# A change to a kernel

A Trainium2 kernel in raw Bass. Each change is traced through the code before it is run; then its result is given, and at the end why.

## The inputs

The reference program's inputs, by name, type and shape:

~~~text
x: float32 [16, 128, 256]
ctx_512: float32 [16, 128, 128]
itok_BxS2xS_0_7: int32 [16, 128, 128]
L0_attn_Wq: float32 [256, 256]
L0_attn_bq: float32 [256]
L0_attn_Wk: float32 [256, 256]
L0_attn_bk: float32 [256]
L0_attn_Wv: float32 [256, 256]
L0_attn_bv: float32 [256]
L0_attn_Wo: float32 [256, 256]
L0_attn_bo: float32 [256]
L0_xattn_proj_in: float32 [8, 512, 256]
L0_xattn_proj_out: float32 [8, 256, 512]
L0_ffn_weight: float32 [256, 256]
~~~

## The kernel

This version passes the check below. Parts that the changes do not touch are left out, as marked.

~~~python
from contextlib import ExitStack
import concourse.bass as bass
from concourse import mybir
ALU = mybir.AluOpType
ACT = mybir.ActivationFunctionType
AX_X = mybir.AxisListType.X
F32 = mybir.dt.float32
BF16 = mybir.dt.bfloat16
F16 = mybir.dt.float16
I32 = mybir.dt.int32
P = 128
BATCH, SEQ, D = 16, 128, 256
HEADS = 16
DH = D // HEADS
TOPK = 32
EXPERTS, HIDDEN = 8, 512
CD = D // P
CH = HIDDEN // P
UB = 2
UT = UB * SEQ
UNITS = BATCH // UB
HG = P // DH
GROUPS = HEADS // HG
TILES = UB * GROUPS
QB = P // HG
BLOCKS = SEQ // QB
FREE_BLOCKS = TOPK // QB
HALF = BLOCKS // 2
VW = DH + 1
SCALE = DH ** -0.5
EPS = 1e-5
MASKED = -1e30
TAKEN = -3e38
ROUND = 1.5 * 2.0 ** 23
QPOS, QNEG = 7, 8
RING_STEPS = 2 * EXPERTS
STAGED = 2
EXPONENT = 1 << 23
def block_at(j):
    return QB * j * (j + 1) // 2
def prob_at(j):
    return 64 * j if j < HALF else 64 * HALF + P * (j - HALF)
S_COLS = block_at(BLOCKS)
P_COLS = prob_at(BLOCKS)
SEL_FROM = prob_at(FREE_BLOCKS)
ROUNDS = TOPK // 8
STAGES = 2 * ROUNDS - 1
SEL_GROUP = (BLOCKS - FREE_BLOCKS) // 2
SEL_STEPS = 2 * STAGES
def expert_steps():
    steps = [("L1", 0, 0), ("L1", 0, 1)]
    for e in range(1, EXPERTS):
        steps += [("L1", e, 0), ("L2", e - 1, 0), ("L1", e, 1), ("L2", e - 1, 1)]
    return steps + [("L2", EXPERTS - 1, 0), ("L2", EXPERTS - 1, 1)]
SLOTS = 4 * EXPERTS
LAG = 11
PREP_SLOTS = 6
def build_schedule(iteration):
    steps = expert_steps()
    at = [[] for _ in range(SLOTS + 4)]
    def put(slot, engine, name, off, *args):
        at[slot].append((engine, name, off, args))
    for s in range(SLOTS):
        kind, e, i = steps[(s - LAG) % SLOTS]
        put(s, "pe", kind, 1 if s >= LAG else 2, e, i)
        if kind == "L1":
            put(s, "act", "relu", 1 if s >= LAG else 2, e, i)
            put(s, "pool", "h_low", 1 if s >= LAG else 2, e, i)
        kind, e, i = steps[(s - LAG - 2) % SLOTS]
        if kind == "L2":
            put(s, "dve", "gated_sum", 1 if s >= LAG + 2 else 2, e, i)
    for k in range(TILES):
        b = 8 * k
        put(b, "dve", "first_max", 0, k)
        put(b + 1, "act", "exp", 0, k)
        for r in range(STAGES):
            put(b + 1 + r // 2, "dve", "select", 0, k, r)
        put(b + 5, "dve", "keep", 0, k)
        n, s = (k + 1 if k < TILES - 1 else 0), b + 4
        put(s, "pe", "scores", 0 if k < TILES - 1 else -1, n)
        put(s + 1, "act", "copy_scores", 0 if k < TILES - 1 else -1, n)
        off, b = (0, b + 8) if k < TILES - 1 else (1, 0)
        b -= 1 if off == 0 else 0
        for half in range(2):
            put(b + half, "pe", "turn_probs", off, k, half)
            put(b + half, "act", "copy_probs", off, k, half)
        put(b + 3, "pe", "attend", off, k)
        put(b + (5 if off == 0 else 4), "dve", "normalise", off, k)
    put(0, "sp", "load_ctx", 1)
    put(0, "sp", "load_x", 1)
    put(4, "pe", "v", 0)
    put(4, "act", "copy_v", 0)
    put(5, "sp", "load_xt", -1)
    put(3, "pool", "x_plus_bo", 1)
    put(5, "pe", "turn_o", 1)
    put(5, "act", "copy_ot", 1)
    put(6, "pe", "out_proj", 1)
    put(6, "dve", "ln1_stats", 1)
    put(6, "pool", "rstd", 1, 0)
    put(7, "dve", "ln1_apply", 1)
    put(8, "pe", "turn_x1", 1)
    put(8, "act", "x1t_high", 1)
    put(8, "dve", "x1t_low", 1)
    for b in range(UB):
        put(4 + b, "dve", "gate_sums", 1, b)
    put(15, "dve", "gate_scale", 1)
    put(13, "dve", "ln2_stats", 2)
    put(13, "pool", "rstd", 2, 1)
    put(15, "dve", "ln2_apply", 2)
    put(16, "pe", "turn_x2", 2)
    put(16, "act", "x2t_high", 2)
    put(16, "dve", "x2t_low", 2)
    put(17, "pe", "hadamard", 2)
    put(17, "dve", "quantise", 2)
    put(18, "act", "to_q4", 2)
    put(20, "pe", "turn_q4", 2)
    put(20, "act", "copy_q4t", 2)
    put(21, "pe", "ffn", 2)
    put(22, "dve", "ln3_stats", 2)
    put(22, "pool", "rstd", 2, 2)
    put(23, "dve", "ln3_apply", 2)
    put(23, "sp", "store", 2)
    put(19, "pe", "q", -1)
    put(19, "act", "copy_q", -1)
    put(22, "pe", "k", -1)
    put(22, "act", "copy_k", -1)
    for k in range(TILES):
        put(22 + k, "pool", "spread_q", -1, k)
    for e in range(EXPERTS):
        for engine, name, after in (("sp", "load_w", 0), ("act", "w_squares", 0), ("pe", "w_sum", 2),
                                    ("dve", "w_scale", 3), ("act", "w_high", 3), ("dve", "w1_low", 5),
                                    ("pool", "w2_low", 5)):
            it, slot = divmod(PREP_SLOTS * e + after, SLOTS)
            if it == iteration:
                put(slot, engine, name, it, e)
    if iteration == 0:
        put(4, "act", "ffn_abs", 0)
        put(5, "pe", "ffn_sum", 0)
        put(6, "dve", "ffn_ternary", 0)
    return [x for slot in at for x in slot]
SCHEDULE = build_schedule(None)
FIRST_SCHEDULES = {0: build_schedule(0), 1: build_schedule(1)}
FIRST_LOOP, LAST_LOOP = 2, UNITS - 2
ITERATIONS = UNITS + 2
def decoder_layer(nc, x, xt, ctx_w, itok, wqt, bq, wkt, bk, wvt, bv, wot, bo, w1t, w2t, ffnt,
                  c_ident, c_hadamard, c_causal, c_heads, out):
    with ExitStack() as stack:
        def sb(name, shape, dt=F32):
            return stack.enter_context(nc.sbuf_tensor(name, shape, dt))
        def sem(name):
            return stack.enter_context(nc.semaphore(name))
        def bank(name):
            return stack.enter_context(nc.psum_tensor(name, [P, 512], F32))
        wq_sb, wk_sb, wv_sb, wo_sb = (sb(n, [P, CD, D]) for n in ("wq_sb", "wk_sb", "wv_sb", "wo_sb"))
        bq_sb, bk_sb, bv_sb = (sb(n, [P, CD]) for n in ("bq_sb", "bk_sb", "bv_sb"))
        bo_sb = sb("bo_sb", [P, D])
        w1_hi, w1_lo = (sb(n, [P, EXPERTS, CD, HIDDEN], F16) for n in ("w1_hi", "w1_lo"))
        w2_hi, w2_lo = (sb(n, [P, EXPERTS, CH, D], F16) for n in ("w2_hi", "w2_lo"))
        w1_raw = sb("w1_raw", [P, STAGED, CD, HIDDEN])
        w2_raw = sb("w2_raw", [P, STAGED, CH, D])
        w_sq = sb("w_sq", [P, EXPERTS, 2])
        w_ms = sb("w_ms", [P, EXPERTS, 2])
        w_half = sb("w_half", [P, EXPERTS, 2], I32)
        w_pow = sb("w_pow", [P, EXPERTS, 2])
        w_inv = sb("w_inv", [P, EXPERTS, 2])
        w_undo = sb("w_undo", [P, EXPERTS])
        had_sb = sb("had_sb", [P, CD, D])
        had_h = sb("had_h", [P, CD, D], F16)
        ffn_sb = sb("ffn_sb", [P, CD, D])
# ... lines 170 to 180 left out
        kt_sb = sb("kt_sb", [P, GROUPS, UT])
        q_spread = sb("q_spread", [P, TILES, BLOCKS, HG, QB])
        v_sb = sb("v_sb", [P, UB * HEADS, VW])
        s_sb = sb("s_sb", [P, 2, S_COLS])
# ... lines 185 to 201 left out
        rstd = sb("rstd", [P, 3, UB])
# ... lines 203 to 211 left out
        gate = sb("gate", [P, UB, EXPERTS])
        h_raw = sb("h_raw", [P, 2, 2, UT])
        h_hi, h_lo = sb("h_hi", [P, 2, CH, UT], F16), sb("h_lo", [P, 2, CH, UT], F16)
        acc = sb("acc", [P, UB, D])
# ... lines 216 to 225 left out
        ps_z = [bank("ps_z0"), bank("ps_z1")]
        ps_o = [bank("ps_o0"), bank("ps_o1")]
        misc_h = ps_misc[:, :].bitcast(BF16)
        s_const, s_qk, s_vo, s_ffnw = sem("s_const"), sem("s_qk"), sem("s_vo"), sem("s_ffnw")
        w_loaded = [sem(f"w_loaded{i}") for i in range(STAGED)]
        w_squared, w_summed, w_step, w_high_ready, w_low_step, w2_low_ready, w_undo_step, had_cast = (
            sem(n) for n in ("w_squared", "w_summed", "w_step", "w_high_ready", "w_low_step", "w2_low_ready",
                             "w_undo_step", "had_cast"))
        s_xt, s_x, s_ctx, s_store = sem("xt_loaded"), sem("x_loaded"), sem("ctx_loaded"), sem("out_stored")
        zeroed, pool_const, cast_done, ffn_prep, ffn_abs, ffn_sum = (
            sem("zeroed"), sem("pool_const"), sem("cast_done"), sem("ffn_prep"), sem("ffn_abs"), sem("ffn_sum"))
        q_ready, k_ready, v_ready, s_ready, pt_ready, pv_ready = (
            sem(n) for n in ("q_ready", "k_ready", "v_ready", "s_ready", "pt_ready", "pv_ready"))
        ot_ready, y_ready, x1t_ready, l1_done, l2_done = (
            sem(n) for n in ("ot_ready", "y_ready", "x1t_ready", "l1_done", "l2_done"))
        x2t_ready, xh_ready, q4t_ready, f_ready = (
            sem(n) for n in ("x2t_ready", "xh_ready", "q4t_ready", "f_ready"))
        q_copied, k_copied, v_copied, s_copied, pt_copied, ot_copied = (
            sem(n) for n in ("q_copied", "k_copied", "v_copied", "s_copied", "pt_copied", "ot_copied"))
        x1t_high, x2t_high, q4t_copied, relu_done, e_ready, q4_ready = (
            sem(n) for n in ("x1t_high", "x2t_high", "q4t_copied", "relu_done", "e_ready", "q4_ready"))
        x1t_low, x2t_low, w1_low_ready = sem("x1t_low"), sem("x2t_low"), sem("w1_low_ready")
        max_ready, nmax_ready, sel_step, p_ready, rsum_ready, o_ready = (
            sem(n) for n in ("max_ready", "nmax_ready", "sel_step", "p_ready", "rsum_ready", "o_ready"))
        t1_ready, t3_ready, gate_summed, gate_ready, acc_done, x1_ready, x2_ready, out_ready = (
            sem(n) for n in ("t1_ready", "t3_ready", "gate_summed", "gate_ready", "acc_done", "x1_ready",
                             "x2_ready", "out_ready"))
        stat_step = [sem(f"stat_step{i}") for i in range(3)]
        dve_held, pool_held = sem("dve_held"), sem("pool_held")
        quant_step, inv_ready, f_scaled = sem("quant_step"), sem("inv_ready"), sem("f_scaled")
        spread_ready, xb_ready, h_low_done = sem("spread_ready"), sem("xb_ready"), sem("h_low_done")
        eps_added = [sem(f"eps_added{i}") for i in range(3)]
        rstd_ready = [sem(f"rstd_ready{i}") for i in range(3)]
        MISC = {
            "q": (q_copied, 1, lambda k: 1), "k": (k_copied, 1, lambda k: 1), "v": (v_copied, 1, lambda k: 1),
            "attend": (o_ready, TILES, lambda k: k + 1), "turn_o": (ot_copied, 1, lambda k: 1),
            "out_proj": (t1_ready, 1, lambda k: 1), "turn_x1": (x1t_low, 1, lambda k: 1),
            "turn_x2": (x2t_low, 1, lambda k: 1),
            "hadamard": (quant_step, 4, lambda k: 3), "turn_q4": (q4t_copied, 1, lambda k: 1),
            "ffn": (f_scaled, 1, lambda k: 1),
        }
        def walk(engine, step, eng):
            def iteration(u, inside):
                for e, name, off, args in (SCHEDULE if inside else FIRST_SCHEDULES.get(u, SCHEDULE)):
                    if e == engine and (inside or 0 <= u - off < UNITS):
                        step(name, u - off, off, *args)
            for u in range(-1, FIRST_LOOP):
                iteration(u, False)
            with eng.Fori(FIRST_LOOP, LAST_LOOP + 1) as u:
                iteration(u, True)
            for u in range(LAST_LOOP + 1, ITERATIONS):
                iteration(u, False)
        def wait(eng, s, value):
            if not isinstance(value, int) or value > 0:
                eng.wait_ge(s, value)
        block = stack.enter_context(nc.Block())
        @block.sync
        def _(sp):
            def rows(a):
                return a.rearrange("(c p) n -> p c n", p=P)
            def load_xt(v):
                wait(sp, v_ready, v)
                sp.dma_start(xt_sb[:, :, :], rows(xt)[:, :, bass.ds(v * UT, UT)]).then_inc(s_xt, 16)
            def step(name, v, off, *args):
                if name == "load_xt":
                    if not isinstance(v, int) or v > 0:
                        load_xt(v)
                elif name == "load_x":
                    wait(sp, xb_ready, v)
                    sp.dma_start(x_sb[:, :, :], x.rearrange("b s d -> s b d")[:, bass.ds(v * UB, UB), :])\
                        .then_inc(s_x, 16)
                elif name == "load_ctx":
                    wait(sp, gate_summed, UB * v)
                    sp.dma_start(ctx_sb[:, :, :], ctx_w.rearrange("b s k -> s b k")[:, bass.ds(v * UB, UB), :])\
                        .then_inc(s_ctx, 16)
                    sp.dma_start(itok_sb[:, :, :], itok.rearrange("b s k -> s b k")[:, bass.ds(v * UB, UB), :])\
                        .then_inc(s_ctx, 16)
                elif name == "load_w":
                    e, = args
                    wait(sp, w1_low_ready, e - STAGED + 1)
                    wait(sp, w2_low_ready, e - STAGED + 1)
                    sp.dma_start(w1_raw[:, e % STAGED, :, :], rows(w1t[e])).then_inc(w_loaded[e % STAGED], 16)
                    sp.dma_start(w2_raw[:, e % STAGED, :, :], rows(w2t[e])).then_inc(w_loaded[e % STAGED], 16)
                elif name == "store":
                    sp.wait_ge(out_ready, v + 1)
                    sp.dma_start(out.rearrange("b s d -> s b d")[:, bass.ds(v * UB, UB), :], out_sb[:, :, :])\
                        .then_inc(s_store, 16)
# ... lines 313 to 324 left out
            walk("sp", step, sp)
            sp.wait_ge(s_store, 16 * (UNITS + 1))
        CONSTS = 5 * 16
        @block.gpsimd
        def _(pool):
            nc.gpsimd.memset(minus_half[:, :], -0.5)
            nc.gpsimd.memset(ones[:, :], 1.0)
            nc.gpsimd.memset(v_sb[:, :, DH:VW], 1.0)
            nc.gpsimd.memset(pt_sb[:, :, :, :, :], 0.0).then_inc(pool_const, 1)
            pool.wait_ge(s_const, CONSTS)
            def step(name, v, off, *args):
                if name == "spread_q":
                    k, = args
                    b, g = divmod(k, GROUPS)
                    pool.wait_ge(q_copied, v + 1)
                    wait(pool, s_ready, 2 * (TILES * (v - 1) + k) + 2)
                    q_in = qt_sb[:, g, b * SEQ:(b + 1) * SEQ].rearrange("p (j a q) -> p j a q", a=1, q=QB)
                    nc.gpsimd.tensor_tensor(
                        q_spread[:, k, :, :, :], q_in.broadcast_to([P, BLOCKS, HG, QB]),
                        head_mask[:, :].rearrange("p (a h c) -> p a h c", a=1, c=1).broadcast_to([P, BLOCKS, HG, QB]),
                        ALU.mult).then_inc(spread_ready, 1)
                elif name == "x_plus_bo":
                    pool.wait_ge(s_x, 16 * (v + 1))
                    if isinstance(v, int) and v == 0:
                        pool.wait_ge(s_vo, 64)
                    wait(pool, t1_ready, v)
                    for b in range(UB):
                        last = nc.gpsimd.tensor_tensor(xb_sb[:, b, :], x_sb[:, b, :], bo_sb[:, :], ALU.add)
                    last.then_inc(xb_ready, 1)
                elif name == "h_low":
                    e, z = args
                    i = RING_STEPS * v + 2 * e + z
                    pool.wait_ge(relu_done, 2 * i + 2)
                    wait(pool, l2_done, RING_STEPS * v + 2 * e - 2)
                    nc.gpsimd.tensor_tensor(h_lo[:, e % 2, 2 * z:2 * z + 2, :], h_raw[:, z, :, :],
                                            h_hi[:, e % 2, 2 * z:2 * z + 2, :], ALU.subtract)\
                        .then_inc(h_low_done, 1)
                elif name == "w2_low":
                    e, = args
                    raw, hi = w2_raw[:, e % STAGED, :, :], w2_hi[:, e, :, :]
                    pool.wait_ge(w_high_ready, e + 1)
                    nc.gpsimd.tensor_scalar(raw, raw, w_pow[:, e, 1:2], 1.0, ALU.mult, ALU.mult)\
                        .then_inc(w_low_step, 1)
                    pool.wait_ge(w_low_step, e + 1)
                    nc.gpsimd.tensor_tensor(w2_lo[:, e, :, :], raw, hi, ALU.subtract).then_inc(w2_low_ready, 1)
                elif name == "rstd":
                    i, = args
                    pool.wait_ge(stat_step[i], 2 * (v + 1))
                    pool.sem_inc(pool_held, 1)
                    nc.gpsimd.tensor_scalar(var_eps[:, i, :], meanvar[:, i, :, 1], EPS, None, ALU.add)\
                        .then_inc(eps_added[i], 1)
                    pool.wait_ge(eps_added[i], v + 1)
                    nc.gpsimd.tensor_tensor(rstd[:, i, :], var_eps[:, i, :], minus_half[:, :], ALU.pow)\
                        .then_inc(rstd_ready[i], 1)
            walk("pool", step, pool)
        @block.scalar
        def _(act):
            act.wait_ge(s_const, CONSTS)
            act.activation(ident_h[:, :], ident[:, :], ACT.Copy)
            act.activation(causal_h[:, :], causal[:, :], ACT.Copy).then_inc(cast_done, 1)
            def step(name, v, off, *args):
                n = TILES * v + args[0] if name in ("exp", "copy_scores", "copy_probs") else None
                if name == "copy_q" or name == "copy_k":
# ... lines 388 to 390 left out
                    if name == "copy_q":
                        wait(act, spread_ready, TILES * v)
                    for g in range(GROUPS):
                        last = act.activation(dst[:, g, :], ps_misc[:, g * UT:(g + 1) * UT], ACT.Identity,
# ... lines 395 to 400 left out
                elif name == "copy_scores":
                    k, = args
                    wait(act, p_ready, n - 1)
                    act.wait_ge(s_ready, 2 * n + 1)
                    act.activation(s_sb[:, k % 2, block_at(HALF):S_COLS], ps_hi[:, 0:S_COLS - block_at(HALF)],
# ... lines 406 to 409 left out
                elif name == "exp":
                    k, = args
                    act.wait_ge(nmax_ready, n + 1)
                    wait(act, p_ready, n - 1)
                    wait(act, pt_ready, 2 * n - 2)
                    for j in range(BLOCKS):
                        m = QB * (j + 1)
# ... lines 417 to 421 left out
                elif name == "copy_probs":
                    k, half = args
                    rows = P if half else P // 2
                    act.wait_ge(pt_ready, 2 * n + half + 1)
                    wait(act, pv_ready, n - 1)
                    act.activation(
                        pt_sb[0:rows, k % 2, :, HALF * half:HALF * (half + 1), :].rearrange("p h j q -> p j h q"),
# ... lines 429 to 444 left out
                elif name == "relu":
                    e, z = args
                    i = RING_STEPS * v + 2 * e + z
                    act.wait_ge(l1_done, i + 1)
                    wait(act, l2_done, RING_STEPS * v + 2 * e - 2)
                    act.activation(h_hi[:, e % 2, 2 * z:2 * z + 2, :],
                                   ps_z[z][:, :].rearrange("p (c t) -> p c t", c=2), ACT.Relu)\
                        .then_inc(relu_done, 1)
                    wait(act, h_low_done, i - 1)
                    act.activation(h_raw[:, z, :, :],
                                   ps_z[z][:, :].rearrange("p (c t) -> p c t", c=2), ACT.Relu)\
# ... lines 456 to 467 left out
                elif name == "w_high":
                    e, = args
                    act.wait_ge(w_step, 3 * (e + 1))
                    act.activation(w1_hi[:, e, :, :], w1_raw[:, e % STAGED, :, :], ACT.Copy,
                                   scale=w_pow[:, e, 0:1])
# ... lines 473 to 483 left out
        def _(pe):
            misc_before = [None]
            def take_misc(name, v, off, k=0):
                if misc_before[0] is not None:
                    s, per_unit, count, v0, off0, k0 = misc_before[0]
                    if not isinstance(v, int) and isinstance(v0, int):
                        v0 = v + (off - off0 - 1)
                    elif isinstance(v, int) and not isinstance(v0, int):
                        v0 = LAST_LOOP - off0
                    pe.wait_ge(s, v0 * per_unit + count(k0))
                misc_before[0] = (*MISC[name], v, off, k)
            def project(w, ready):
                for g in range(GROUPS):
                    for c in range(CD):
                        last = pe.matmul(ps_misc[:, g * UT:(g + 1) * UT], w[:, c, g * P:(g + 1) * P],
                                         xt_sb[:, c, :], start=c == 0, stop=c == CD - 1)
                last.then_inc(ready, 1)
            def rows_by(lhs_parts, rhs, ready):
                terms = [(lhs, c) for c in range(CD) for lhs in lhs_parts]
                for b in range(UB):
                    for n, (lhs, c) in enumerate(terms):
                        last = pe.matmul(ps_misc[:, b * D:(b + 1) * D], lhs[:, c, b * SEQ:(b + 1) * SEQ],
                                         rhs[:, c, :], start=n == 0, stop=n == len(terms) - 1)
                last.then_inc(ready, 1)
            def turn(src, idn, ready, dst):
                for c in range(CD):
                    for b in range(UB):
                        last = pe.transpose(dst[:, c * UT + b * SEQ:c * UT + (b + 1) * SEQ],
                                            src[:, b, c * P:(c + 1) * P], idn[:, :])
                last.then_inc(ready, 1)
            def step(name, v, off, *args):
# ... lines 515 to 531 left out
                elif name == "scores":
# ... lines 533 to 539 left out
                    for half, ps in ((1, ps_hi), (0, ps_lo)):
                        wait(pe, s_copied, 2 * n - half)
                        base, end = block_at(HALF * half), block_at(HALF * (half + 1))
                        pe.matmul(ps[:, 0:end - base], ident_h[:, :], causal_h[:, base:end], start=True, stop=True,
# ... lines 544 to 551 left out
                elif name == "turn_probs":
                    k, half = args
                    n = TILES * v + k
                    pe.wait_ge(p_ready, n + 1)
                    wait(pe, pt_copied, 2 * n + half)
                    for i in range(HALF):
                        at = prob_at(HALF * half + i)
                        last = pe.transpose(ps_pt[:, i * P:(i + 1) * P], p_sb[:, k % 2, at:at + P], ident[:, :])
                    last.then_inc(pt_ready, 1)
                elif name == "attend":
                    k, = args
                    n = TILES * v + k
                    b, g = divmod(k, GROUPS)
                    pe.wait_ge(pt_copied, 2 * n + 2)
                    pe.wait_ge(v_copied, v + 1)
# ... lines 567 to 569 left out
                    last.then_inc(pv_ready, 1)
                elif name == "turn_o":
                    pe.wait_ge(o_ready, TILES * (v + 1))
                    turn(o_sb, ident, ot_ready, ps_misc)
                elif name == "out_proj":
                    pe.wait_ge(ot_copied, v + 1)
                    rows_by([ot_sb], wo_sb, y_ready)
                elif name == "turn_x1":
                    pe.wait_ge(x1_ready, v + 1)
                    turn(x1, ident, x1t_ready, ps_misc)
                elif name == "L1":
                    e, z = args
                    i = RING_STEPS * v + 2 * e + z
                    if e == 0 and z == 0:
                        pe.wait_ge(x1t_low, v + 1)
                    if off == 2 or isinstance(v, int):
                        pe.wait_ge(w1_low_ready, e + 1)
                    wait(pe, relu_done, 2 * i - 2)
                    for d in range(2):
                        at = (2 * z + d) * P
                        terms = [(w, x, c) for c in range(CD) for w, x in ((w1_lo, x1t_hi), (w1_hi, x1t_lo),
                                                                           (w1_hi, x1t_hi))]
                        for n, (w, x, c) in enumerate(terms):
                            last = pe.matmul(ps_z[z][:, d * UT:(d + 1) * UT], w[:, e, c, at:at + P], x[:, c, :],
                                             start=n == 0, stop=n == len(terms) - 1)
                    last.then_inc(l1_done, 1)
                elif name == "L2":
                    e, b = args
                    i = RING_STEPS * v + 2 * e + b
                    if off == 2 or isinstance(v, int):
                        pe.wait_ge(w2_low_ready, e + 1)
                    pe.wait_ge(h_low_done, RING_STEPS * v + 2 * e + 2)
                    wait(pe, acc_done, i - 1)
                    if isinstance(v, int) and v == 0 and e == 0:
                        pe.wait_ge(*((w_step, 3 * EXPERTS - 2), (ffn_prep, 1))[b])
                    terms = [(h, w, c) for c in range(CH) for h, w in ((h_lo, w2_hi), (h_hi, w2_lo), (h_hi, w2_hi))]
                    for n, (h, w, c) in enumerate(terms):
                        last = pe.matmul(ps_o[b][:, 0:D], h[:, e % 2, c, b * SEQ:(b + 1) * SEQ], w[:, e, c, :],
                                         start=n == 0, stop=n == len(terms) - 1)
                    last.then_inc(l2_done, 1)
                elif name == "w_sum":
                    e, = args
                    pe.wait_ge(w_squared, e + 1)
                    wait(pe, w_step, 3 * e - 2)
                    pe.matmul(ps_o[0][:, 0:2], ones[:, :], w_sq[:, e, :], start=True, stop=True)\
                        .then_inc(w_summed, 1)
                elif name == "turn_x2":
                    pe.wait_ge(x2_ready, v + 1)
                    turn(x2, ident, x2t_ready, ps_misc)
                elif name == "hadamard":
                    pe.wait_ge(x2t_low, v + 1)
                    pe.wait_ge(had_cast, 1)
                    rows_by([x2t_lo, x2t_hi], had_h, xh_ready)
                elif name == "turn_q4":
                    pe.wait_ge(q4_ready, v + 1)
                    turn(q4, ident_h, q4t_ready, misc_h)
                elif name == "ffn":
                    pe.wait_ge(q4t_copied, v + 1)
                    pe.wait_ge(ffn_prep, 3)
                    rows_by([q4t], tern_sb, f_ready)
            pe.wait_ge(s_qk, 32)
            walk("pe", step, pe)
        @block.vector
        def _(dve):
            V = nc.vector
            def layernorm_stats(i, src, v):
                for b in range(UB):
                    last = V.bn_stats(stats[:, i, b, :], src[:, b, :])
                last.then_inc(stat_step[i], 1)
                dve.wait_ge(stat_step[i], 2 * v + 1)
                dve.sem_inc(dve_held, 1)
                for b in range(UB):
                    last = V.bn_aggr(meanvar[:, i, b, :], stats[:, i, b, :])
                last.then_inc(stat_step[i], 1)
            def layernorm_apply(i, dst, src, v, ready):
                dve.wait_ge(rstd_ready[i], v + 1)
                for b in range(UB):
                    last = V.tensor_scalar(dst[:, b, :], src[:, b, :], meanvar[:, i, b, 0:1], rstd[:, i, b:b + 1],
                                           ALU.subtract, ALU.mult)
                last.then_inc(ready, 1)
            def step(name, v, off, *args):
                if name == "first_max":
                    k, = args
                    n = TILES * v + k
                    dve.wait_ge(s_copied, 2 * n + 2)
                    wait(dve, e_ready, n - 1)
                    dve.sem_inc(dve_held, 1)
                    for j in range(BLOCKS):
# ... lines 658 to 662 left out
                elif name == "select":
                    k, r = args
                    n = TILES * v + k
                    if r == 0:
                        wait(dve, p_ready, n)
                    for i, j in enumerate(range(FREE_BLOCKS, BLOCKS)):
                        m = QB * (j + 1)
# ... lines 670 to 683 left out
                elif name == "keep":
# ... lines 685 to 687 left out
                    dve.wait_ge(sel_step, SEL_STEPS * (n + 1))
                    wait(dve, pt_ready, 2 * n - 2)
                    V.scalar_tensor_tensor(p_sb[:, k % 2, SEL_FROM:P_COLS], taken[:, SEL_FROM:P_COLS], TAKEN,
                                           e_sb[:, k % 2, SEL_FROM:P_COLS], ALU.is_equal, ALU.mult)\
                        .then_inc(p_ready, 1)
                elif name == "normalise":
# ... lines 694 to 696 left out
                    dve.wait_ge(pv_ready, n + 1)
                    wait(dve, ot_ready, v)
                    pv = ps_misc[:, 0:HG * VW].rearrange("p (h c) -> p h c", c=VW)
                    V.reciprocal(rsum[:, :], pv[:, :, DH]).then_inc(rsum_ready, 1)
# ... lines 701 to 722 left out
                elif name == "gate_scale":
                    dve.wait_ge(gate_summed, UB * (v + 1))
                    dve.wait_ge(w_undo_step, 2)
                    wait(dve, acc_done, RING_STEPS * v)
                    undo = w_undo[:, :].rearrange("p (b e) -> p b e", b=1).broadcast_to([P, UB, EXPERTS])
                    V.tensor_tensor(gate[:, :, :], gate_raw[:, :, :], undo, ALU.mult).then_inc(gate_ready, 1)
                elif name in ("x1t_low", "x2t_low"):
                    high, hi, lo, done = ((x1t_high, x1t_hi, x1t_lo, x1t_low) if name == "x1t_low"
# ... lines 731 to 734 left out
                elif name == "ffn_ternary":
                    dve.wait_ge(ffn_sum, 1)
                    V.tensor_scalar(wscale[:, :], ps_o[1][:, 0:D], 1.0 / D, 1e-5, ALU.mult, ALU.max)\
                        .then_inc(ffn_prep, 1)
                    dve.wait_ge(ffn_prep, 1)
                    for c in range(CD):
                        V.scalar_tensor_tensor(tmp_a[:, c, :], wscale[:, :], 0.5, ffn_sb[:, c, :], ALU.mult,
                                               ALU.is_lt)
                        last = V.scalar_tensor_tensor(tmp_b[:, c, :], wscale[:, :], -0.5, ffn_sb[:, c, :], ALU.mult,
                                                      ALU.is_gt)
                    last.then_inc(ffn_prep, 1)
                    dve.wait_ge(ffn_prep, 2)
                    V.tensor_tensor(tern_sb[:, :, :], tmp_a[:, :, :], tmp_b[:, :, :], ALU.subtract)\
                        .then_inc(ffn_prep, 1)
                elif name == "w1_low":
                    e, = args
                    dve.wait_ge(w_high_ready, e + 1)
                    for c in range(CD):
                        last = V.scalar_tensor_tensor(w1_lo[:, e, c, :], w1_raw[:, e % STAGED, c, :],
                                                      w_pow[:, e, 0:1], w1_hi[:, e, c, :], ALU.mult, ALU.subtract)
                    last.then_inc(w1_low_ready, 1)
                elif name == "w_scale":
                    e, = args
                    dve.wait_ge(w_summed, e + 1)
                    V.tensor_scalar(w_ms[:, e, :], ps_o[0][:, 0:2], 1.0 / (HIDDEN * D), 1e-36, ALU.mult, ALU.max)\
                        .then_inc(w_step, 1)
                    dve.wait_ge(w_step, 3 * e + 1)
                    V.tensor_scalar(w_half[:, e, :], w_ms[:, e, :].bitcast(I32), 24, None, ALU.logical_shift_right)\
                        .then_inc(w_step, 1)
                    dve.wait_ge(w_step, 3 * e + 2)
                    V.tensor_scalar(w_pow[:, e, :].bitcast(I32), w_half[:, e, :], -float(EXPONENT),
                                    190.0 * EXPONENT, ALU.mult, ALU.add).then_inc(w_step, 1)
                    if e == EXPERTS - 1:
                        dve.wait_ge(w_step, 3 * EXPERTS)
                        V.tensor_scalar(w_inv[:, :, :].bitcast(I32), w_pow[:, :, :].bitcast(I32), -1.0,
                                        254.0 * EXPONENT, ALU.mult, ALU.add).then_inc(w_undo_step, 1)
                        dve.wait_ge(w_undo_step, 1)
                        V.tensor_tensor(w_undo[:, :], w_inv[:, :, 0], w_inv[:, :, 1], ALU.mult)\
                            .then_inc(w_undo_step, 1)
                elif name == "gated_sum":
                    e, b = args
                    i = RING_STEPS * v + 2 * e + b
                    dve.wait_ge(l2_done, i + 1)
                    if e == 0:
                        dve.wait_ge(gate_ready, v + 1)
                        wait(dve, x2_ready, v)
                    else:
                        dve.wait_ge(acc_done, i - 1)
                    prev = x1 if e == 0 else acc
                    V.scalar_tensor_tensor(acc[:, b, :], ps_o[b][:, 0:D], gate[:, b, e:e + 1], prev[:, b, :],
                                           ALU.mult, ALU.add).then_inc(acc_done, 1)
                elif name == "ln2_stats":
                    dve.wait_ge(acc_done, RING_STEPS * (v + 1))
                    layernorm_stats(1, acc, v)
                elif name == "ln2_apply":
                    layernorm_apply(1, x2, acc, v, x2_ready)
                elif name == "quantise":
                    dve.wait_ge(xh_ready, v + 1)
                    xh = ps_misc[:, :].rearrange("p (b n) -> p b n", b=UB)
                    V.tensor_reduce(amax[:, :], xh, AX_X, ALU.max, apply_absolute_value=True)\
                        .then_inc(quant_step, 1)
                    dve.wait_ge(quant_step, 4 * v + 1)
                    V.tensor_scalar(xscale[:, :], amax[:, :], 1e-5, 1.0 / QPOS, ALU.max, ALU.mult)\
                        .then_inc(quant_step, 1)
                    dve.wait_ge(quant_step, 4 * v + 2)
                    V.reciprocal(xscale_inv[:, :], xscale[:, :]).then_inc(inv_ready, 1)
                    dve.wait_ge(inv_ready, v + 1)
                    for b in range(UB):
                        last = V.tensor_scalar(rounded[:, b, :], xh[:, b, :], xscale_inv[:, b:b + 1], ROUND,
                                               ALU.mult, ALU.add)
                    last.then_inc(quant_step, 1)
                    dve.wait_ge(quant_step, 4 * v + 3)
                    V.tensor_scalar(clipped[:, :, :], rounded[:, :, :], ROUND - QNEG, ROUND + QPOS, ALU.max,
                                    ALU.min).then_inc(quant_step, 1)
                elif name == "ln3_stats":
                    dve.wait_ge(f_ready, v + 1)
                    for b in range(UB):
# ... lines 812 to 817 left out
                    layernorm_stats(2, t3, v)
                elif name == "ln3_apply":
                    dve.wait_ge(s_store, 16 * (v + 1))
                    layernorm_apply(2, out_sb, t3, v, out_ready)
# ... lines 822 to 826 left out
_INPUTS = ["x", "xt", "ctx_w", "itok", "wqt", "bq", "wkt", "bk", "wvt", "bv", "wot", "bo", "w1t", "w2t", "ffnt",
           "c_ident", "c_hadamard", "c_causal", "c_heads"]
def kernel(x, ctx_512, itok_BxS2xS_0_7, L0_attn_Wq, L0_attn_bq, L0_attn_Wk, L0_attn_bk, L0_attn_Wv, L0_attn_bv,
# ... lines 830 to 837 left out
    def by_chunk(bias):
        return np.asarray(bias).reshape(CD, P).T
# ... lines 840 to 856 left out
    args = [nc.dram_tensor(n, a.shape, mb.dt.from_np(a.dtype), kind="ExternalInput").ap() for n, a in arrays.items()]
    out = nc.dram_tensor("out", (BATCH, SEQ, D), mb.dt.float32, kind="ExternalOutput").ap()
# ... lines 859 to 862 left out
~~~

## The check

Each version is built for the chip and then run in the instruction-level simulator with its race detector on. The run must end, and the outputs must be finite and agree with the reference within bounds. A version can fail by a data race, a semaphore race, a deadlock, NaN or inf, wrong values, a read of memory that it has not written, or a refusal by the build. The simulator fills memory that was never written with NaN and refuses most reads of bytes that still belong to an earlier tile. The race detector takes semaphore waits and drains, with what follows from them, as order. Queue order serves between TensorE's matmuls and transposes, except in the row-tile case below; on another engine it does not order a compute instruction's write after an earlier compute instruction's read, whatever the distance. It also counts as data races, when nothing orders them, two engines on one PSUM bank and 32-partition quadrant, reads included; two matmuls from different row tiles of one tiling mode into one bank and quadrant; and two Pool instructions in which different Q7 cores both read or both write the same 16 partitions, the cores being counted from each operand's start partition. A wait on an engine's compute instruction covers its earlier compute instructions. Most reads of SBUF or PSUM bytes last written under another tensor's name are refused, padding included.

## Change 1, to the kernel above

~~~diff
--- before.py
+++ after.py
@@ -53,95 +53,119 @@
         steps += [("L1", e, 0), ("L2", e - 1, 0), ("L1", e, 1), ("L2", e - 1, 1)]
     return steps + [("L2", EXPERTS - 1, 0), ("L2", EXPERTS - 1, 1)]
 SLOTS = 4 * EXPERTS
-LAG = 11
+STEADY = {
+    "lag": 11,
+    "gated_sum": 2,
+    "exp": 1, "select": 1, "pace": 1, "keep": 5, "scores": 1, "scores_next_unit": 2, "copy_scores": 1, "turn_probs": 7, "turn_probs2": 8, "attend": 10,
+    "normalise": 11,
+    "v": 4, "x_plus_bo": 3, "gate_sums": 4, "turn_o": 5, "out_proj": 6, "ln1_stats": 6, "ln1_apply": 7,
+    "turn_x1": 8, "gate_scale": 13,
+    "ln2_stats": 13, "ln2_apply": 15, "turn_x2": 16, "hadamard": 17, "quantise": 17, "to_q4": 18, "turn_q4": 20,
+    "ffn": 21, "ln3_stats": 22, "ln3_apply": 23,
+    "q": 19, "k": 22, "spread_q": 22,
+}
+DRAINING = STEADY | {}
+FILLING = STEADY | {"gate_scale": 15, "scores": 4, "scores_next_unit": 4, "attend": 10, "normalise": 12}
 PREP_SLOTS = 6
+PREP = {"load_w": 0, "w_squares": 0, "w_sum": 2, "w_scale": 3, "w_high": 3, "w1_low": 5, "w2_low": 5}
 def build_schedule(iteration):
+    slot = STEADY if iteration is None else FILLING if iteration < FIRST_LOOP else DRAINING
     steps = expert_steps()
-    at = [[] for _ in range(SLOTS + 4)]
-    def put(slot, engine, name, off, *args):
-        at[slot].append((engine, name, off, args))
+    placed = []
+    def put(s, engine, name, off, *args):
+        placed.append((s, (engine, name, off, args)))
+    lag = slot["lag"]
     for s in range(SLOTS):
-        kind, e, i = steps[(s - LAG) % SLOTS]
-        put(s, "pe", kind, 1 if s >= LAG else 2, e, i)
+        kind, e, i = steps[(s - lag) % SLOTS]
+        off = 1 if s >= lag else 2
+        put(s, "pe", kind, off, e, i)
         if kind == "L1":
-            put(s, "act", "relu", 1 if s >= LAG else 2, e, i)
-            put(s, "pool", "h_low", 1 if s >= LAG else 2, e, i)
-        kind, e, i = steps[(s - LAG - 2) % SLOTS]
-        if kind == "L2":
-            put(s, "dve", "gated_sum", 1 if s >= LAG + 2 else 2, e, i)
+            put(s, "act", "relu", off, e, i)
+            put(s, "pool", "h_low", off, e, i)
+        s_sum = lag + slot["gated_sum"]
+        kind, e, i = steps[(s - s_sum) % SLOTS]
+        if kind == "L2" and i == 1:
+            for b in range(UB):
+                put(s, "dve", "gated_sum", 1 if s >= s_sum else 2, e, b)
     for k in range(TILES):
-        b = 8 * k
+        b = (SLOTS // TILES) * k
         put(b, "dve", "first_max", 0, k)
-        put(b + 1, "act", "exp", 0, k)
+        put(b + slot["exp"], "act", "exp", 0, k)
         for r in range(STAGES):
-            put(b + 1 + r // 2, "dve", "select", 0, k, r)
-        put(b + 5, "dve", "keep", 0, k)
-        n, s = (k + 1 if k < TILES - 1 else 0), b + 4
-        put(s, "pe", "scores", 0 if k < TILES - 1 else -1, n)
-        put(s + 1, "act", "copy_scores", 0 if k < TILES - 1 else -1, n)
-        off, b = (0, b + 8) if k < TILES - 1 else (1, 0)
-        b -= 1 if off == 0 else 0
-        for half in range(2):
-            put(b + half, "pe", "turn_probs", off, k, half)
-            put(b + half, "act", "copy_probs", off, k, half)
-        put(b + 3, "pe", "attend", off, k)
-        put(b + (5 if off == 0 else 4), "dve", "normalise", off, k)
+            put(b + slot["select"] + r // 2 * slot["pace"], "dve", "select", 0, k, r)
+        put(b + slot["keep"], "dve", "keep", 0, k)
+        if k < TILES - 1:
+            s, off, n = b + slot["scores"], 0, k + 1
+        else:
+            s, off, n = b + slot["scores_next_unit"], -1, 0
+        put(s, "pe", "scores", off, n)
+        put(s + slot["copy_scores"], "act", "copy_scores", off, n)
+        for name in ("turn_probs", "turn_probs2", "attend", "normalise"):
+            s = b + (slot[name])
+            off = 0
+            if k == TILES - 1:
+                s, off = max(s - SLOTS, 0), 1
+            if name[:4] == "turn":
+                half = int(name == "turn_probs2")
+                put(s, "pe", "turn_probs", off, k, half)
+                put(s, "act", "copy_probs", off, k, half)
+            else:
+                put(s, "pe" if name == "attend" else "dve", name, off, k)
     put(0, "sp", "load_ctx", 1)
     put(0, "sp", "load_x", 1)
-    put(4, "pe", "v", 0)
-    put(4, "act", "copy_v", 0)
-    put(5, "sp", "load_xt", -1)
-    put(3, "pool", "x_plus_bo", 1)
-    put(5, "pe", "turn_o", 1)
-    put(5, "act", "copy_ot", 1)
-    put(6, "pe", "out_proj", 1)
-    put(6, "dve", "ln1_stats", 1)
-    put(6, "pool", "rstd", 1, 0)
-    put(7, "dve", "ln1_apply", 1)
-    put(8, "pe", "turn_x1", 1)
-    put(8, "act", "x1t_high", 1)
-    put(8, "dve", "x1t_low", 1)
+    put(slot["v"], "pe", "v", 0)
+    put(slot["v"], "act", "copy_v", 0)
+    put(slot["v"] + 1, "sp", "load_xt", -1)
+    put(slot["x_plus_bo"], "pool", "x_plus_bo", 1)
     for b in range(UB):
-        put(4 + b, "dve", "gate_sums", 1, b)
-    put(15, "dve", "gate_scale", 1)
-    put(13, "dve", "ln2_stats", 2)
-    put(13, "pool", "rstd", 2, 1)
-    put(15, "dve", "ln2_apply", 2)
-    put(16, "pe", "turn_x2", 2)
-    put(16, "act", "x2t_high", 2)
-    put(16, "dve", "x2t_low", 2)
-    put(17, "pe", "hadamard", 2)
-    put(17, "dve", "quantise", 2)
-    put(18, "act", "to_q4", 2)
-    put(20, "pe", "turn_q4", 2)
-    put(20, "act", "copy_q4t", 2)
-    put(21, "pe", "ffn", 2)
-    put(22, "dve", "ln3_stats", 2)
-    put(22, "pool", "rstd", 2, 2)
-    put(23, "dve", "ln3_apply", 2)
-    put(23, "sp", "store", 2)
-    put(19, "pe", "q", -1)
-    put(19, "act", "copy_q", -1)
-    put(22, "pe", "k", -1)
-    put(22, "act", "copy_k", -1)
+        put(slot["gate_sums"] + b, "dve", "gate_sums", 1, b)
+    put(slot["turn_o"], "pe", "turn_o", 1)
+    put(slot["turn_o"], "act", "copy_ot", 1)
+    put(slot["out_proj"], "pe", "out_proj", 1)
+    put(slot["ln1_stats"], "dve", "ln1_stats", 1)
+    put(slot["ln1_stats"], "pool", "rstd", 1, 0)
+    put(slot["ln1_apply"], "dve", "ln1_apply", 1)
+    put(slot["turn_x1"], "pe", "turn_x1", 1)
+    put(slot["turn_x1"], "act", "x1t_high", 1)
+    put(slot["turn_x1"], "dve", "x1t_low", 1)
+    put(slot["gate_scale"], "dve", "gate_scale", 1)
+    put(slot["ln2_stats"], "dve", "ln2_stats", 2)
+    put(slot["ln2_stats"], "pool", "rstd", 2, 1)
+    put(slot["ln2_apply"], "dve", "ln2_apply", 2)
+    put(slot["turn_x2"], "pe", "turn_x2", 2)
+    put(slot["turn_x2"], "act", "x2t_high", 2)
+    put(slot["turn_x2"], "dve", "x2t_low", 2)
+    put(slot["hadamard"], "pe", "hadamard", 2)
+    put(slot["quantise"], "dve", "quantise", 2)
+    put(slot["to_q4"], "act", "to_q4", 2)
+    put(slot["turn_q4"], "pe", "turn_q4", 2)
+    put(slot["turn_q4"], "act", "copy_q4t", 2)
+    put(slot["ffn"], "pe", "ffn", 2)
+    put(slot["ln3_stats"], "dve", "ln3_stats", 2)
+    put(slot["ln3_stats"], "pool", "rstd", 2, 2)
+    put(slot["ln3_apply"], "dve", "ln3_apply", 2)
+    put(slot["ln3_apply"], "sp", "store", 2)
+    put(slot["q"], "pe", "q", -1)
+    put(slot["q"], "act", "copy_q", -1)
+    put(slot["k"], "pe", "k", -1)
+    put(slot["k"], "act", "copy_k", -1)
     for k in range(TILES):
-        put(22 + k, "pool", "spread_q", -1, k)
+        put(slot["spread_q"] + k, "pool", "spread_q", -1, k)
     for e in range(EXPERTS):
-        for engine, name, after in (("sp", "load_w", 0), ("act", "w_squares", 0), ("pe", "w_sum", 2),
-                                    ("dve", "w_scale", 3), ("act", "w_high", 3), ("dve", "w1_low", 5),
-                                    ("pool", "w2_low", 5)):
-            it, slot = divmod(PREP_SLOTS * e + after, SLOTS)
+        for engine, name in (("sp", "load_w"), ("act", "w_squares"), ("pe", "w_sum"), ("dve", "w_scale"),
+                             ("act", "w_high"), ("dve", "w1_low"), ("pool", "w2_low")):
+            it, s = divmod(PREP_SLOTS * e + PREP[name], SLOTS)
             if it == iteration:
-                put(slot, engine, name, it, e)
+                put(s, engine, name, it, e)
     if iteration == 0:
         put(4, "act", "ffn_abs", 0)
         put(5, "pe", "ffn_sum", 0)
         put(6, "dve", "ffn_ternary", 0)
-    return [x for slot in at for x in slot]
-SCHEDULE = build_schedule(None)
-FIRST_SCHEDULES = {0: build_schedule(0), 1: build_schedule(1)}
+    return [step for _, step in sorted(placed, key=lambda x: x[0])]
 FIRST_LOOP, LAST_LOOP = 2, UNITS - 2
 ITERATIONS = UNITS + 2
+SCHEDULE = build_schedule(None)
+SCHEDULES = {u: build_schedule(u) for u in (-1, 0, 1, UNITS, UNITS + 1)}
 def decoder_layer(nc, x, xt, ctx_w, itok, wqt, bq, wkt, bk, wvt, bv, wot, bo, w1t, w2t, ffnt,
                   c_ident, c_hadamard, c_causal, c_heads, out):
     with ExitStack() as stack:
@@ -266,7 +290,7 @@
         }
         def walk(engine, step, eng):
             def iteration(u, inside):
-                for e, name, off, args in (SCHEDULE if inside else FIRST_SCHEDULES.get(u, SCHEDULE)):
+                for e, name, off, args in (SCHEDULE if inside else SCHEDULES.get(u, SCHEDULE)):
                     if e == engine and (inside or 0 <= u - off < UNITS):
                         step(name, u - off, off, *args)
             for u in range(-1, FIRST_LOOP):
@@ -599,12 +623,14 @@
                     if off == 2 or isinstance(v, int):
                         pe.wait_ge(w2_low_ready, e + 1)
                     pe.wait_ge(h_low_done, RING_STEPS * v + 2 * e + 2)
-                    wait(pe, acc_done, i - 1)
+                    wait(pe, acc_done, i - b - 2)
                     if isinstance(v, int) and v == 0 and e == 0:
-                        pe.wait_ge(*((w_step, 3 * EXPERTS - 2), (ffn_prep, 1))[b])
+                        pe.wait_ge(w_step, 3 * EXPERTS - 2)
+                        pe.wait_ge(ffn_prep, 1)
                     terms = [(h, w, c) for c in range(CH) for h, w in ((h_lo, w2_hi), (h_hi, w2_lo), (h_hi, w2_hi))]
                     for n, (h, w, c) in enumerate(terms):
-                        last = pe.matmul(ps_o[b][:, 0:D], h[:, e % 2, c, b * SEQ:(b + 1) * SEQ], w[:, e, c, :],
+                        last = pe.matmul(ps_o[e % 2][:, b * D:(b + 1) * D],
+                                         h[:, e % 2, c, b * SEQ:(b + 1) * SEQ], w[:, e, c, :],
                                          start=n == 0, stop=n == len(terms) - 1)
                     last.then_inc(l2_done, 1)
                 elif name == "w_sum":
@@ -774,14 +800,14 @@
                 elif name == "gated_sum":
                     e, b = args
                     i = RING_STEPS * v + 2 * e + b
-                    dve.wait_ge(l2_done, i + 1)
+                    dve.wait_ge(l2_done, i - b + 2)
                     if e == 0:
                         dve.wait_ge(gate_ready, v + 1)
                         wait(dve, x2_ready, v)
                     else:
                         dve.wait_ge(acc_done, i - 1)
                     prev = x1 if e == 0 else acc
-                    V.scalar_tensor_tensor(acc[:, b, :], ps_o[b][:, 0:D], gate[:, b, e:e + 1], prev[:, b, :],
+                    V.scalar_tensor_tensor(acc[:, b, :], ps_o[e % 2][:, b * D:(b + 1) * D], gate[:, b, e:e + 1], prev[:, b, :],
                                            ALU.mult, ALU.add).then_inc(acc_done, 1)
                 elif name == "ln2_stats":
                     dve.wait_ge(acc_done, RING_STEPS * (v + 1))
~~~

### Trace

**Step 1. The hunks.**
- Schedule: `LAG` becomes `STEADY["lag"]`. Slots come from `STEADY`, `DRAINING` or `FILLING`. `gated_sum` is placed for both b after L2(e,1). Steady `scores` move from +4 to +1 (+2 for the next unit's tile 0), steady `normalise` from +12 to +11, and steady `gate_scale` from 15 to 13. Tile 3's tail steps move in every table.
- `SCHEDULES` now covers iterations -1, 0, 1, 8 and 9; `walk` reads it.
- L2: PSUM target is `ps_o[e % 2][:, b*D:(b+1)*D]`, the acc_done wait is `i - b - 2`, and unit 0 expert 0 waits both `w_step` and `ffn_prep`.
- gated_sum: waits `l2_done >= i - b + 2` and reads `ps_o[e % 2]` at column b*D.

**Step 2. Build order and names.** HG=8, GROUPS=2, TILES=4, BLOCKS=8, UNITS=8, SLOTS=32. `build_schedule` reads `FIRST_LOOP`, which is assigned before the first call. `sorted` is stable on the slot key, so order inside a slot stays put-order. The highest slot is 29 for copy_scores in filling, and tile 3 is clamped by `max(s - SLOTS, 0)`: 31→0, 32→0, 34→2, 35→3 (filling 36→4), always off 1. Each step still occurs once per unit, because the offs agree in all tables. Iteration 7 falls back to `SCHEDULE`. Nothing is lost or doubled.

**Step 3. Does L2 overwrite a bank still being read?** With D=256, b=1 takes columns 256:512 of a 512-column fp32 bank, so it fits. `i - b - 2` is 16v+2e-2.
- v=0, e=0: -2, no wait; the explicit waits remain.
- v=0, e=2: waits 2, so both sums of expert 0 are done, and bank 0 was theirs.
- v=3, e=0: waits 46, experts up to 6 of unit 2; bank 0's last user was expert 6.
- v=3, e=1: waits 48, expert 7 of unit 2, bank 1's last user.

Expert e-2 is exactly the previous holder of bank e%2. Closed.

**Step 4. Two accumulation groups in one bank.** L2(e,1) begins with `start=True`, which per the Trainium skill's PSUM page clears has_written bits over the bank and quadrants, not data. Group b=0 has issued its last matmul before that; steps between them are L1 of e+1, in `ps_z`. No matmul adds to columns 0:256 afterwards until L2(e+2,0), which starts afresh. The b=0 sum survives.

**Step 5. Can DVE read while PE writes the same bank?** gated_sum(e,0) waits l2_done ≥ 16v+2e+2, the same as b=1 (i-1+2). Both halves are therefore complete. L2(e+1,·) writes the other bank, and L2(e+2,0) is held by step 3. Had b=0 waited only for i+1, L2(e,1) would have collided with it; `i - b + 2` closes that.

**Step 6. acc chain.** For e=1, b=0 the wait is 16v+1, meaning (0,0) is done; for b=1 it is 16v+2, meaning (0,1) is done. Each reads its own acc half after that half was written. e=0 waits `x2_ready` v, so ln2_apply of the former unit has finished with acc. The x1 read follows l2_done → L1 → x1t_low → turn_x1 → x1_ready. The next unit's ln1_apply overwrites x1 after DVE has waited on acc_done 16v+2 at e=1, b=1. Ordered.

**Step 7. Placement of sums and deadlock.** L2(e,1) has index 5+4e for e<7 and 31 for e=7, at slots 16, 20, 24, 28, 0, 4, 8, 10. The sums sit at 18, 22, 26, 30, 2, 6, 10, 12, the last four with off 2. L2(e+2,0) has index 11+4e for e≤4 against sum index 7+4e. L2(7,0), index 30, needs expert 5's sums at 27. Across units, L2(0,0) at slot 14 needs expert 6's (slot 10), and L2(1,0) at slot 18 needs expert 7's (slot 12). ln2_stats at slot 13 follows slot 12. No PE wait points at a later DVE step.

**Step 8. Preparation sharing ps_o.** w_sum(7) is at 6*7+2=44, iteration 1 slot 12; w_scale(7) is at slot 13. L2(0,0) of unit 0 is at iteration 1 slot 14 and waits w_step ≥ 22, which is the first w_scale(7) operation that reads `ps_o[0]` (3*7+1). Bank 1's ternary read is covered by `ffn_prep` ≥ 1, from iteration 0 slot 6, and PE carries that wait on to L2(1,0). Neither wait is circular.

**Step 9. gate_scale at 13.** It needs `w_undo_step` 2, made by w_scale(7) in iteration 1 slot 13 on the same queue. gate_scale would precede w_scale inside slot 13 by put-order, and would hang. But iteration 1 is built with `FILLING`, where gate_scale is 15. In iteration 2 the undo is already made. The write to `gate` waits acc_done 16v, met by slot 12. The gate_raw reads end before the next gate_sums, since gated_sum waits `gate_ready`.

**Step 10. Earlier scores.** PE slot 8k+1 runs scores of n+1, needing s_copied of tile n: its copy is at 8(k-1)+2, or slot 27 of the previous steady iteration (29 in filling). copy_scores(n+1) waits p_ready ≥ n, i.e. keep(n-1), which frees s_sb's other half; keep(n-1) is at 8k-3. For next-unit tile 0, scores at 26 come after k at 22 and spread_q(0) at 22; tile 1 at slot 1 follows its spread at 23. Spread of unit v+1 waits for scores of unit v, tile 3, now slot 17. kt_sb's overwrite guard is in lines left out, but the scores reading it moved earlier relative to copy_k, not later.

**Step 11. The `take_misc` chain.** The steady order of ps_misc users is attend3 at 2, v 4, turn_o 5, out_proj 6, turn_x1 8, attend0 10, turn_x2 16, hadamard 17, attend1 18, q 19, turn_q4 20, ffn 21, k 22, attend2 26. On loop entry, the first user attend3 has off 1 and the last before it is attend2 with off 0, giving v0 = v = u-1, which is correct on every trip. The last user is attend2 in `FILLING` also. v at 4 needs o_ready from normalise at 3 (4 in filling), which depends only on attend at 2. q at 19 in filling needs normalise(1) at slot 20, whose DVE predecessors need PE only up to slot 18. No cycle.

**Step 12. Tile 3's probability turns in slot 0.** PE turn half 1 waits pt_copied 2n+1, and ACT copies half 0 then half 1 in the same order. keep(3) was at slot 29. attend at 2 waits 2n+2, and copy_v at 4 comes after. Alternation holds.

**Step 13. Weighing.** No fault was found. The riskiest access is the DVE read of `ps_o[e % 2]`, with both batches in one bank; `l2_done >= i - b + 2` with `acc_done >= i - b - 2` closes it. The nearest deadlock, gate_scale before w_scale(7), is closed by `FILLING`'s 15. What remains is the left-out lines of select, exp and scores, where waits could lean on old placement. The forecast is a pass.

Verdict before the run: it passes the check (chance of passing: 90 in 100).

### Result

The version passed the check.

## Why change 1 passed

A near version failed with a data race:

~~~text
PsumBankConflict: PSUM bank conflict (core 0): PE WRITE(ps_o0) and the earlier DVE READ(ps_o0) both use PSUM bank 6, partitions 0-31, and nothing orders them: the earlier instruction is DVE instruction #399 and engine PE is only synchronized with DVE instructions through #393.
[cut]
~~~

From that version to this one (the hunks that bear on the fault; 3 others are left out):

~~~diff
--- before.py
+++ after.py
@@ -623,10 +624,11 @@
                         pe.wait_ge(w2_low_ready, e + 1)
                     pe.wait_ge(h_low_done, RING_STEPS * v + 2 * e + 2)
-                    wait(pe, acc_done, i - 3)
+                    wait(pe, acc_done, i - b - 2)
                     if isinstance(v, int) and v == 0 and e == 0:
-                        pe.wait_ge(*((w_step, 3 * EXPERTS - 2), (ffn_prep, 1))[b])
+                        pe.wait_ge(w_step, 3 * EXPERTS - 2)
+                        pe.wait_ge(ffn_prep, 1)
                     terms = [(h, w, c) for c in range(CH) for h, w in ((h_lo, w2_hi), (h_hi, w2_lo), (h_hi, w2_hi))]
                     for n, (h, w, c) in enumerate(terms):
-                        last = pe.matmul(ps_o[b][:, (e % 2) * D:(e % 2 + 1) * D],
+                        last = pe.matmul(ps_o[e % 2][:, b * D:(b + 1) * D],
                                          h[:, e % 2, c, b * SEQ:(b + 1) * SEQ], w[:, e, c, :],
                                          start=n == 0, stop=n == len(terms) - 1)
@@ -799,5 +801,5 @@
                     e, b = args
                     i = RING_STEPS * v + 2 * e + b
-                    dve.wait_ge(l2_done, i + 1)
+                    dve.wait_ge(l2_done, i - b + 2)
                     if e == 0:
                         dve.wait_ge(gate_ready, v + 1)
@@ -806,5 +808,5 @@
                         dve.wait_ge(acc_done, i - 1)
                     prev = x1 if e == 0 else acc
-                    V.scalar_tensor_tensor(acc[:, b, :], ps_o[b][:, (e % 2) * D:(e % 2 + 1) * D], gate[:, b, e:e + 1], prev[:, b, :],
+                    V.scalar_tensor_tensor(acc[:, b, :], ps_o[e % 2][:, b * D:(b + 1) * D], gate[:, b, e:e + 1], prev[:, b, :],
                                            ALU.mult, ALU.add).then_inc(acc_done, 1)
                 elif name == "ln2_stats":
~~~

The change lets L2 run further ahead of `gated_sum`, so PE could write a PSUM bank while DVE reads it. The PSUM skill page and the message give the rule: two engines on one bank and quadrant need an order, even at disjoint columns.

The near version used `ps_o[b]` with columns chosen by `e % 2`, and waited `acc_done, i - 3`. That covers sums up to index i-4, which is (e-2, b). It leaves out index i-2, (e-1, b), which reads the same bank in its other columns. The message shows this kind of pair: PE WRITE(ps_o0) against DVE READ(ps_o0), instruction #399, with PE synchronized only through #393. Which experts these are is likely, not printed.

Here `ps_o[e % 2]` gives each expert a bank. L2 waits `acc_done, i - b - 2`, which is 16v+2e-2, so both sums of e-2, the bank's last reader, are done. The opposite direction is kept by `l2_done, i - b + 2`, which is 16v+2e+2: no sum reads before both halves are written. `start=True` for b=1 clears bits only, after b=0's group has finished.

The kernel before the change used `ps_o[b]` with `acc_done, i - 1`, which covers index i-2.

On a chip. No chip run of this version is shown, and a pass in the simulator leaves that open.

The trace in hindsight. Steps 3 and 5 decided it.

Step 1, "Tile 3's tail steps move in every table": the first turn stays at slot 0, and filling `normalise` stays at 4.

Step 2, "The highest slot is 29": expert steps reach 31 and `gated_sum` reaches 30.

Step 4, "steps between them are L1 of e+1": other PE steps also fall between, such as attend(1) at 18 and `q` at 19 between L2(1,0) and L2(1,1), and for e=7 no expert step does. None of them writes `ps_o` once unit 0's L2 steps have begun, so the conclusion stands.

Step 7, "No PE wait points at a later DVE step": too wide. In filling, `q` at slot 19 waits for normalise(1) at slot 20, as step 11 itself says. It holds for the waits of L2 on `acc_done`.

Step 10, "Spread of unit v+1 waits for scores of unit v, tile 3": this is so for tile 3's spread only. The spread of tile k waits for the scores of tile k.

Step 11, "depends only on attend at 2": `normalise` also waits `ot_ready`, and queues behind DVE work such as the `gated_sum` at slot 2, which needs L2(4,1) at slot 0. These come earlier, so no cycle follows.

Step 10 left the `kt_sb` guard to left-out lines; step 11 assumes unprinted `take_misc` calls; step 13 doubted waits in select, exp and scores. The pass settles these for the simulator only.

To carry over. When a change alters which PSUM bank or column half a matmul group uses and how far PE runs ahead, find the last reader of the whole bank, not of the columns, and recount the waits in both directions.
